# GpSimd set-up of the rounded identity and the bias row masks in a hand-synchronised four-layer GNN kernel: instruction order and waits

A Trainium2 kernel in raw Bass, reviewed for correctness before it was run.

## The reference

~~~python
import numpy as np
import jax
import jax.numpy as jnp
def _softmax(x, axis=-1):
    return jax.nn.softmax(x, axis=axis)
def _gelu(x):
    return jax.nn.gelu(x, approximate=True)
def _silu(x):
    return jax.nn.silu(x)
def _sigmoid(x):
    return jax.nn.sigmoid(x)
def _layernorm(x, axis=-1, eps=1e-05):
    m = jnp.mean(x, axis=axis, keepdims=True)
    v = jnp.var(x, axis=axis, keepdims=True)
    return (x - m) / jnp.sqrt(v + eps)
def _scatter_add(tgt, idx, src, axis=0):
    return tgt.at[idx].add(src)
def _segment_sum(src, seg, n):
    return jax.ops.segment_sum(src, seg, n)
kernel_name = 'mk_gnn_resnorm_d4_gnn_r8_18636d'
def setup_inputs(seed: int=0):
    np.random.seed(seed)
    _w = jnp.asarray
    def _rec_inputs():
        import jax
        import jax.numpy as jnp
        _gk = jax.random.key(seed)
        x = -0.0005207 + 1.001 * jax.random.normal(jax.random.fold_in(_gk, 1), (512, 512), jnp.float32)
        _s = jax.random.randint(jax.random.fold_in(_gk, 2), (4096,), 0, 512, jnp.int32)
        _d = jax.random.randint(jax.random.fold_in(_gk, 3), (4096,), 0, 512, jnp.int32)
        _loop = jnp.arange(512, dtype=jnp.int32)
        src = jnp.concatenate([_s, _d, _loop])
        dst = jnp.concatenate([_d, _s, _loop])
        _o = jnp.argsort(dst, stable=True)
        src = src[_o]
        dst = dst[_o]
        edge_type_4 = jax.random.randint(jax.random.fold_in(_gk, 13), (8704,), 0, 4, jnp.int32)
        edge_weight = jax.random.uniform(jax.random.fold_in(_gk, 14), (8704,), jnp.float32, 0.0, 0.999996)
        return (x, src, dst, edge_type_4, edge_weight)
    x, src, dst, edge_type_4, edge_weight = _rec_inputs()
    def _L0_gnn_setup():
        import jax, jax.numpy as jnp
        import numpy as np
        EMBED_DIM = 512
        NUM_HEADS = 8
        HEAD_DIM = EMBED_DIM // NUM_HEADS
        N = 512
        E = 16384
        EPS = 1e-05
        NEG = -1000000000.0
        def layer_norm(x, g, b):
            mu = jnp.mean(x, axis=-1, keepdims=True)
            var = jnp.mean(jnp.square(x - mu), axis=-1, keepdims=True)
            return (x - mu) * jax.lax.rsqrt(var + EPS) * g + b
        key = jax.random.key(seed)
        ks = jax.random.split(key, 12)
        D = EMBED_DIM
        s = 1.0 / np.sqrt(D)
        return {'x': jax.random.normal(ks[0], (N, D), jnp.float32), 'edge_index': jax.random.randint(ks[1], (2, E), 0, N, jnp.int64), 'edge_weight': jax.random.uniform(ks[2], (E,), jnp.float32), 'Wqkv': jax.random.normal(ks[3], (3 * D, D), jnp.float32) * s, 'bqkv': jnp.zeros((3 * D,), jnp.float32), 'Wo': jax.random.normal(ks[4], (D, D), jnp.float32) * s, 'bo': jnp.zeros((D,), jnp.float32), 'W1': jax.random.normal(ks[5], (D, D), jnp.float32) * s, 'b1': jnp.zeros((D,), jnp.float32), 'g1': jnp.ones((D,), jnp.float32), 'beta1': jnp.zeros((D,), jnp.float32), 'g2': jnp.ones((D,), jnp.float32), 'beta2': jnp.zeros((D,), jnp.float32)}
    _L0_gnn_all = _L0_gnn_setup()
    _L0_gnn_in = {k: v for k, v in _L0_gnn_all.items() if k in ('Wqkv', 'bqkv', 'Wo', 'bo', 'W1', 'b1', 'g1', 'beta1', 'g2', 'beta2')}
    del _L0_gnn_all
    def _L1_gnn_setup():
        import jax, jax.numpy as jnp
        import numpy as np
        N_NODES = 1250
        N_EDGES = 20000
        D_IN = 512
        D_OUT = 512
        key = jax.random.key(seed)
        k1, k2, k3 = jax.random.split(key, 3)
        x = jax.random.normal(k1, (N_NODES, D_IN), dtype=jnp.float32)
        W = jax.random.normal(k2, (D_IN, D_OUT), dtype=jnp.float32) * (1.0 / np.sqrt(D_IN))
        b = jnp.zeros((D_OUT,), dtype=jnp.float32)
        edge_index = jax.random.randint(k3, (2, N_EDGES), 0, N_NODES, dtype=jnp.int32)
        return {'x': x, 'W': W, 'b': b, 'edge_index': edge_index}
    _L1_gnn_all = _L1_gnn_setup()
    _L1_gnn_in = {k: v for k, v in _L1_gnn_all.items() if k in ('W', 'b')}
    del _L1_gnn_all
    def _L2_gnn_setup():
        import jax, jax.numpy as jnp
        import numpy as np
        N = 1250
        E = 20000
        DIM = 512
        R = 4
        EPS = 1e-05
        def layer_norm(h, w, b):
            mu = jnp.mean(h, axis=-1, keepdims=True)
            var = jnp.mean((h - mu) ** 2, axis=-1, keepdims=True)
            return (h - mu) * jax.lax.rsqrt(var + EPS) * w + b
        key = jax.random.key(seed)
        ks = jax.random.split(key, 12)
        s = 0.02
        inp = {'x': jax.random.normal(ks[0], (N, DIM), dtype=jnp.float32), 'edge_index': jax.random.randint(ks[1], (2, E), 0, N, dtype=jnp.int64), 'edge_type': jax.random.randint(ks[2], (E,), 0, R, dtype=jnp.int64), 'self_W': jax.random.normal(ks[3], (DIM, DIM), dtype=jnp.float32) * s, 'self_b': jnp.zeros((DIM,), dtype=jnp.float32), 'rel_W': jax.random.normal(ks[4], (R, DIM, DIM), dtype=jnp.float32) * s, 'rel_b': jnp.zeros((R, DIM), dtype=jnp.float32), 'ln1_w': jnp.ones((DIM,), dtype=jnp.float32), 'ln1_b': jnp.zeros((DIM,), dtype=jnp.float32), 'W1': jax.random.normal(ks[5], (DIM, 2 * DIM), dtype=jnp.float32) * s, 'b1': jnp.zeros((2 * DIM,), dtype=jnp.float32), 'W2': jax.random.normal(ks[6], (2 * DIM, DIM), dtype=jnp.float32) * s, 'b2': jnp.zeros((DIM,), dtype=jnp.float32), 'ln2_w': jnp.ones((DIM,), dtype=jnp.float32), 'ln2_b': jnp.zeros((DIM,), dtype=jnp.float32)}
        return inp
    _L2_gnn_all = _L2_gnn_setup()
    _L2_gnn_in = {k: v for k, v in _L2_gnn_all.items() if k in ('self_W', 'self_b', 'rel_W', 'rel_b', 'ln1_w', 'ln1_b', 'W1', 'b1', 'W2', 'b2', 'ln2_w', 'ln2_b')}
    del _L2_gnn_all
    def _L3_gnn_setup():
        import jax, jax.numpy as jnp
        import numpy as np
        N, E, DM, H, DFF = (2500, 80000, 512, 8, 256)
        DK = DM // H
        def _layernorm(x, g, b, eps=1e-05):
            mu = jnp.mean(x, axis=-1, keepdims=True)
            var = jnp.mean(jnp.square(x - mu), axis=-1, keepdims=True)
            return (x - mu) * jax.lax.rsqrt(var + eps) * g + b
        key = jax.random.key(seed)
        ks = jax.random.split(key, 12)
        s = 0.02
        h = jax.random.normal(ks[0], (N, DM), dtype=jnp.float32)
        src = jax.random.randint(ks[1], (E,), 0, N, dtype=jnp.int32)
        dst = jnp.sort(jax.random.randint(ks[2], (E,), 0, N, dtype=jnp.int32))
        return {'h': h, 'src': src, 'dst': dst, 'Wq': jax.random.normal(ks[3], (DM, DM), dtype=jnp.float32) * s, 'Wk': jax.random.normal(ks[4], (DM, DM), dtype=jnp.float32) * s, 'Wv': jax.random.normal(ks[5], (DM, DM), dtype=jnp.float32) * s, 'Wo': jax.random.normal(ks[6], (DM, DM), dtype=jnp.float32) * s, 'ln1_g': jnp.ones((DM,), jnp.float32), 'ln1_b': jnp.zeros((DM,), jnp.float32), 'ln2_g': jnp.ones((DM,), jnp.float32), 'ln2_b': jnp.zeros((DM,), jnp.float32), 'W1': jax.random.normal(ks[7], (DM, DFF), dtype=jnp.float32) * s, 'b1': jnp.zeros((DFF,), jnp.float32), 'W2': jax.random.normal(ks[8], (DFF, DM), dtype=jnp.float32) * s, 'b2': jnp.zeros((DM,), jnp.float32)}
    _L3_gnn_all = _L3_gnn_setup()
    _L3_gnn_in = {k: v for k, v in _L3_gnn_all.items() if k in ('Wq', 'Wk', 'Wv', 'Wo', 'ln1_g', 'ln1_b', 'ln2_g', 'ln2_b', 'W1', 'b1', 'W2', 'b2')}
    del _L3_gnn_all
    return {'x': x, 'src': src, 'dst': dst, 'edge_type_4': edge_type_4, 'edge_weight': edge_weight, 'L0_gnn_Wqkv': _L0_gnn_in['Wqkv'], 'L0_gnn_bqkv': _L0_gnn_in['bqkv'], 'L0_gnn_Wo': _L0_gnn_in['Wo'], 'L0_gnn_bo': _L0_gnn_in['bo'], 'L0_gnn_W1': _L0_gnn_in['W1'], 'L0_gnn_b1': _L0_gnn_in['b1'], 'L0_gnn_g1': _L0_gnn_in['g1'], 'L0_gnn_beta1': _L0_gnn_in['beta1'], 'L0_gnn_g2': _L0_gnn_in['g2'], 'L0_gnn_beta2': _L0_gnn_in['beta2'], 'L1_gnn_W': _L1_gnn_in['W'], 'L1_gnn_b': _L1_gnn_in['b'], 'L2_gnn_self_W': _L2_gnn_in['self_W'], 'L2_gnn_self_b': _L2_gnn_in['self_b'], 'L2_gnn_rel_W': _L2_gnn_in['rel_W'], 'L2_gnn_rel_b': _L2_gnn_in['rel_b'], 'L2_gnn_ln1_w': _L2_gnn_in['ln1_w'], 'L2_gnn_ln1_b': _L2_gnn_in['ln1_b'], 'L2_gnn_W1': _L2_gnn_in['W1'], 'L2_gnn_b1': _L2_gnn_in['b1'], 'L2_gnn_W2': _L2_gnn_in['W2'], 'L2_gnn_b2': _L2_gnn_in['b2'], 'L2_gnn_ln2_w': _L2_gnn_in['ln2_w'], 'L2_gnn_ln2_b': _L2_gnn_in['ln2_b'], 'L3_gnn_Wq': _L3_gnn_in['Wq'], 'L3_gnn_Wk': _L3_gnn_in['Wk'], 'L3_gnn_Wv': _L3_gnn_in['Wv'], 'L3_gnn_Wo': _L3_gnn_in['Wo'], 'L3_gnn_ln1_g': _L3_gnn_in['ln1_g'], 'L3_gnn_ln1_b': _L3_gnn_in['ln1_b'], 'L3_gnn_ln2_g': _L3_gnn_in['ln2_g'], 'L3_gnn_ln2_b': _L3_gnn_in['ln2_b'], 'L3_gnn_W1': _L3_gnn_in['W1'], 'L3_gnn_b1': _L3_gnn_in['b1'], 'L3_gnn_W2': _L3_gnn_in['W2'], 'L3_gnn_b2': _L3_gnn_in['b2']}
def reference(x, src, dst, edge_type_4, edge_weight, L0_gnn_Wqkv, L0_gnn_bqkv, L0_gnn_Wo, L0_gnn_bo, L0_gnn_W1, L0_gnn_b1, L0_gnn_g1, L0_gnn_beta1, L0_gnn_g2, L0_gnn_beta2, L1_gnn_W, L1_gnn_b, L2_gnn_self_W, L2_gnn_self_b, L2_gnn_rel_W, L2_gnn_rel_b, L2_gnn_ln1_w, L2_gnn_ln1_b, L2_gnn_W1, L2_gnn_b1, L2_gnn_W2, L2_gnn_b2, L2_gnn_ln2_w, L2_gnn_ln2_b, L3_gnn_Wq, L3_gnn_Wk, L3_gnn_Wv, L3_gnn_Wo, L3_gnn_ln1_g, L3_gnn_ln1_b, L3_gnn_ln2_g, L3_gnn_ln2_b, L3_gnn_W1, L3_gnn_b1, L3_gnn_W2, L3_gnn_b2):
    import jax
    import jax.numpy as jnp
    def _L0_gnn_ref(x, edge_index, edge_weight, Wqkv, bqkv, Wo, bo, W1, b1, g1, beta1, g2, beta2):
        import jax, jax.numpy as jnp
        import numpy as np
        EMBED_DIM = 512
        NUM_HEADS = 8
        HEAD_DIM = EMBED_DIM // NUM_HEADS
        N = 512
        E = 16384
        EPS = 1e-05
        NEG = -1000000000.0
        def layer_norm(x, g, b):
            mu = jnp.mean(x, axis=-1, keepdims=True)
            var = jnp.mean(jnp.square(x - mu), axis=-1, keepdims=True)
            return (x - mu) * jax.lax.rsqrt(var + EPS) * g + b
        n = x.shape[0]
        src, dst = (edge_index[0], edge_index[1])
        diag = jnp.arange(n)
        bias = jnp.full((n, n), NEG, dtype=x.dtype)
        bias = bias.at[diag, diag].set(0.0)
        bias = bias.at[dst, src].set(edge_weight.astype(x.dtype))
        qkv = x @ Wqkv.T + bqkv
        q, k, v = jnp.split(qkv, 3, axis=-1)
        q = q.reshape(n, NUM_HEADS, HEAD_DIM).transpose(1, 0, 2)
        k = k.reshape(n, NUM_HEADS, HEAD_DIM).transpose(1, 0, 2)
        v = v.reshape(n, NUM_HEADS, HEAD_DIM).transpose(1, 0, 2)
        scores = jnp.einsum('hnd,hmd->hnm', q, k) / np.sqrt(HEAD_DIM)
        scores = scores + bias[None, :, :]
        attn = jax.nn.softmax(scores, axis=-1)
        out = jnp.einsum('hnm,hmd->hnd', attn, v)
        out = out.transpose(1, 0, 2).reshape(n, EMBED_DIM)
        attn_out = out @ Wo.T + bo
        h = layer_norm(x + attn_out, g1, beta1)
        h = layer_norm(h + (h @ W1.T + b1), g2, beta2)
        return h
    def _L1_gnn_ref(x, W, b, edge_index):
        import jax, jax.numpy as jnp
        import numpy as np
        N_NODES = 1250
        N_EDGES = 20000
        D_IN = 512
        D_OUT = 512
        N = x.shape[0]
        self_loops = jnp.arange(N, dtype=edge_index.dtype)
        src = jnp.concatenate([edge_index[0], self_loops])
        dst = jnp.concatenate([edge_index[1], self_loops])
        ones = jnp.ones(src.shape[0], dtype=x.dtype)
        deg = jax.ops.segment_sum(ones, dst, num_segments=N)
        dinv_sqrt = jnp.where(deg > 0, jax.lax.rsqrt(deg), 0.0)
        norm = dinv_sqrt[src] * dinv_sqrt[dst]
        h = x @ W
        msgs = h[src] * norm[:, None]
        agg = jax.ops.segment_sum(msgs, dst, num_segments=N)
        return jax.nn.relu(agg + b)
    def _L2_gnn_ref(x, edge_index, edge_type, self_W, self_b, rel_W, rel_b, ln1_w, ln1_b, W1, b1, W2, b2, ln2_w, ln2_b):
        import jax, jax.numpy as jnp
        import numpy as np
        N = 1250
        E = 20000
        DIM = 512
        R = 4
        EPS = 1e-05
        def layer_norm(h, w, b):
            mu = jnp.mean(h, axis=-1, keepdims=True)
            var = jnp.mean((h - mu) ** 2, axis=-1, keepdims=True)
            return (h - mu) * jax.lax.rsqrt(var + EPS) * w + b
        n = x.shape[0]
        src, dst = (edge_index[0], edge_index[1])
        h_all = jnp.einsum('nd,rdf->nrf', x, rel_W) + rel_b
        msg = h_all[src, edge_type]
        agg = jax.ops.segment_sum(msg, dst, num_segments=n)
        deg = jax.ops.segment_sum(jnp.ones_like(dst, dtype=x.dtype), dst, num_segments=n)
        agg = agg / jnp.maximum(deg, 1.0)[:, None]
        h = x @ self_W + self_b + agg
        x1 = layer_norm(x + h, ln1_w, ln1_b)
        f = jax.nn.gelu(x1 @ W1 + b1, approximate=False) @ W2 + b2
        out = layer_norm(x1 + f, ln2_w, ln2_b)
        return out
    def _L3_gnn_ref(h, src, dst, Wq, Wk, Wv, Wo, ln1_g, ln1_b, ln2_g, ln2_b, W1, b1, W2, b2):
        import jax, jax.numpy as jnp
        import numpy as np
        N, E, DM, H, DFF = (2500, 80000, 512, 8, 256)
        DK = DM // H
        def _layernorm(x, g, b, eps=1e-05):
            mu = jnp.mean(x, axis=-1, keepdims=True)
            var = jnp.mean(jnp.square(x - mu), axis=-1, keepdims=True)
            return (x - mu) * jax.lax.rsqrt(var + eps) * g + b
        n = h.shape[0]
        q = (h @ Wq).reshape(n, H, DK)
        k = (h @ Wk).reshape(n, H, DK)
        v = (h @ Wv).reshape(n, H, DK)
        e = jnp.einsum('ehd,ehd->eh', k[src], q[dst]) / np.sqrt(DK).astype(np.float32)
        m = jax.ops.segment_max(e, dst, num_segments=n)
        ex = jnp.exp(e - m[dst])
        z = jax.ops.segment_sum(ex, dst, num_segments=n)
        attn = ex / z[dst]
        a = jax.ops.segment_sum(attn[:, :, None] * v[src], dst, num_segments=n)
        a = a.reshape(n, DM)
        o = a @ Wo
        x = _layernorm(h + o, ln1_g, ln1_b)
        f = jax.nn.relu(x @ W1 + b1) @ W2 + b2
        return _layernorm(x + f, ln2_g, ln2_b)
    edge_index = jnp.stack([src, dst])
    x = _layernorm(x + _L0_gnn_ref(x, edge_index, edge_weight, L0_gnn_Wqkv, L0_gnn_bqkv, L0_gnn_Wo, L0_gnn_bo, L0_gnn_W1, L0_gnn_b1, L0_gnn_g1, L0_gnn_beta1, L0_gnn_g2, L0_gnn_beta2), axis=-1)
    x = _layernorm(x + _L1_gnn_ref(x, L1_gnn_W, L1_gnn_b, edge_index), axis=-1)
    x = _layernorm(x + _L2_gnn_ref(x, edge_index, edge_type_4, L2_gnn_self_W, L2_gnn_self_b, L2_gnn_rel_W, L2_gnn_rel_b, L2_gnn_ln1_w, L2_gnn_ln1_b, L2_gnn_W1, L2_gnn_b1, L2_gnn_W2, L2_gnn_b2, L2_gnn_ln2_w, L2_gnn_ln2_b), axis=-1)
    x = _layernorm(x + _L3_gnn_ref(x, src, dst, L3_gnn_Wq, L3_gnn_Wk, L3_gnn_Wv, L3_gnn_Wo, L3_gnn_ln1_g, L3_gnn_ln1_b, L3_gnn_ln2_g, L3_gnn_ln2_b, L3_gnn_W1, L3_gnn_b1, L3_gnn_W2, L3_gnn_b2), axis=-1)
    return x
_drawn_inputs = setup_inputs
def setup_inputs(seed=0):
    import zlib
    import numpy as np
    out = dict(_drawn_inputs(seed))
    spreads = {'L0_gnn_bqkv': (0.0, 0.1),
     'L0_gnn_bo': (0.0, 0.1),
     'L0_gnn_b1': (0.0, 0.1),
     'L0_gnn_g1': (1.0, 0.2),
     'L0_gnn_beta1': (0.0, 0.1),
     'L0_gnn_g2': (1.0, 0.2),
     'L0_gnn_beta2': (0.0, 0.1),
     'L1_gnn_b': (0.0, 0.1),
     'L2_gnn_self_b': (0.0, 0.1),
     'L2_gnn_rel_b': (0.0, 0.318),
     'L2_gnn_ln1_w': (1.0, 0.2),
     'L2_gnn_ln1_b': (0.0, 0.1),
     'L2_gnn_b1': (0.0, 0.432),
     'L2_gnn_b2': (0.0, 0.1),
     'L2_gnn_ln2_w': (1.0, 0.2),
     'L2_gnn_ln2_b': (0.0, 0.1),
     'L3_gnn_ln1_g': (1.0, 0.2),
     'L3_gnn_ln1_b': (0.0, 0.1),
     'L3_gnn_ln2_g': (1.0, 0.2),
     'L3_gnn_ln2_b': (0.0, 0.1),
     'L3_gnn_b1': (0.0, 0.739),
     'L3_gnn_b2': (0.0, 0.1)}
    factors = {'L3_gnn_Wq': 8.0, 'L3_gnn_Wk': 8.0}
    for name, (base, spread) in spreads.items():
        noise = np.random.default_rng([zlib.crc32(name.encode()), seed]).standard_normal(out[name].shape)
        drawn = base * np.exp(spread * noise) if base else spread * noise
        out[name] = jnp.asarray(drawn.astype(out[name].dtype))
    for name, factor in factors.items():
        out[name] = (out[name] * factor).astype(out[name].dtype)
    return out
~~~

## The kernel before

This version failed with a data race:

~~~text
RaceCondition: Serialization hazard (Pool instruction with Q7 core 0 reading SBUF partitions 32-47 then Pool instruction with Q7 core 2 reading SBUF partitions 32-47): the earlier instruction is Pool instruction #25 and engine Pool is only synchronized with Pool instructions through #23 when the current instruction issues; two Q7 cores both reading, or both writing, the same 16 SBUF partitions at the same time can corrupt data and hang the Pool engine (seen on trn2 hardware). Make the Pool engine wait for the earlier instruction's completion before it issues the current one.
Earlier instruction:
I-301 :  PL TensorScalarPtr out=[dt.float32r@masks_set+16512:[[512, 2], [1, 128]]] in=[dt.float32@ident_set+4096:[[128, 2], [1, 128]], 0, 1] op0=AluOpType.mult reverse0=False op1=AluOpType.add reverse1=False apply_transpose=False is_tensor_scalar_addr=False is_scalar_tensor_tensor=False is_tensor_tensor_scan=False negate_second_output=False  update:S[masks_ready]++1
Current instruction:
I-304 :  PL TensorScalarPtr out=[dt.float32r@ident_r_set:[[128, 128], [1, 128]]] in=[dt.float32@ident_set:[[128, 128], [1, 128]], 1] op0=AluOpType.mult reverse0=False op1=AluOpType.bypass reverse1=False apply_transpose=False is_tensor_scalar_addr=False is_scalar_tensor_tensor=False is_tensor_tensor_scan=False negate_second_output=False  update:S[masks_ready]++1
~~~

Parts that the change does not touch are left out, as marked.

~~~python
from contextlib import ExitStack
import numpy as np
import concourse.bass as bass
from concourse import mybir
F32, F32R = mybir.dt.float32, mybir.dt.float32r
F16, BF16 = mybir.dt.float16, mybir.dt.bfloat16
I32, U32, I16 = mybir.dt.int32, mybir.dt.uint32, mybir.dt.int16
ALU = mybir.AluOpType
ACT = mybir.ActivationFunctionType
AX_X = mybir.AxisListType.X
P = 128
N = 512
D = 512
T = N // P
K = D // P
E = 8704
CHUNKS = E // P
WINDOW = 3
GROUP = 4
CELLS = N * N
HEADS = 8
HD = D // HEADS
ITEMS = HEADS * T
RING = 4
TBLOCKS = CHUNKS // RING
CBLOCKS = (8, 9)
FIRST_PLACED = 2
BASE = 4736.0
MIDDLE = 2304.0
ROUND = 12582912.0
MASK = 1e9
OUT_OF_RANGE = float(2 ** 20)
EPS = 1e-5
WSLOTS = 3
SP = 6
# ... lines 36 to 38 left out
EXACT = 4096
assert E < 3 * (EXACT + 1)
WEIGHTS = ([("w0_q", K, D), ("w0_k", K, D), ("w0_v", K, D), ("w0_o", K, D), ("w0_1", K, D), ("w1", K, D), ("w2_self", K, D)]
# ... lines 42 to 44 left out
W = {name: n for n, (name, _, _) in enumerate(WEIGHTS)}
QUARTERS = [(n, k) for n, (name, ks, _) in enumerate(WEIGHTS) for k in range(ks) if name != "w0_k"]
# ... lines 47 to 96 left out
PLAN = psum_plan()
LOWS_AT = {**{6 + 4 * f: (0, [f]) for f in range(K)}, **{22 + 8 * f: (2, [f]) for f in range(K)}}
PAIR = 2 * T
BATCHES = ITEMS // 4
# ... lines 101 to 103 left out
W_LAST = {"w0_q": ("q0", 3), "w0_k": ("k0", 3), "w0_v": ("v0", 3), "w0_o": ("o0", 3), "w0_1": ("f0", 3), "w1": ("g1", 3),
          "w2_self": ("self2", 3), **{f"w2_rel{r}": ("msg", r, 3) for r in range(4)}, "w2_1a": ("hid2", 3), "w2_1b": ("hid2", 7), "w2_2a": ("f2", 3), "w2_2b": ("f2", 3),
          "w3_q": ("q3", 3), "w3_k": ("k3", 3), "w3_v": ("v3", 3), "w3_o": ("o3", 3), "w3_1": ("hid3", 3), "w3_2": ("f3", 3)}
def build(nc, x0, x0t, row_ids_d, edges, edge_rows, edge_w, weights, rows_of, cols_of, rel_b, ident_d, iota_d, later_d, out):
    keys_dram = nc.dram_tensor("edge_keys", (1, E), F32, kind="Internal").ap()
    counts_dram = nc.dram_tensor("count_rows", (T * T * P, N), I16, kind="Internal").ap()
    bias_dram = nc.dram_tensor("edge_bias", (CELLS, 1), F32, kind="Internal").ap()
    by_tile = lambda d: d.rearrange("(i p n) o -> p i (n o)", i=T, p=P)
    with ExitStack() as ctx:
        def sb(name, shape, dt):
            return ctx.enter_context(nc.sbuf_tensor(name, shape, dt))
        def region(*phases):
            made = {}
            for phase in phases[:-1]:
                with ExitStack() as c:
                    for name, shape, dt in phase:
                        made[name] = c.enter_context(nc.sbuf_tensor(name, shape, dt))
# ... lines 121 to 123 left out
        def sem(name):
            return ctx.enter_context(nc.semaphore(name))
        bank = [ctx.enter_context(nc.psum_tensor(f"bank{b}", [P, 512], F32)) for b in range(8)]
        ident = sb("ident", [P, P], F32)
        early = region([("iota", [P, 2 * N], F16)], [("call_b", [P, 2, N], I16)])
        iota = early["iota"]
        ident_r = sb("ident_r", [P, P], F32R)
        const = sb("const", [P, 4], F32)
        ef = sb("ef", [P, 3, CHUNKS], F32)
# ... lines 133 to 155 left out
        wraw = sb("wraw", [P, 3, D], F32)
        nbias = sb("nbias", [P, T, N], F32)
        xh = region([("keyb", [P, E + (WINDOW - 1) * P], F32)],
                    [("gap7", [P, 24 * 256], F32), ("ql", [P, K, N], F32R)],
                    [("counth3", [P, T, N], F32R)],
                    [("counts", [P, 2, 2, T, N], I16), ("x", [P, T, D], F32), ("h", [P, T, D], F32),
                     ("rel_rows", [P, D], F32), ("deg_rows", [P, N], F32)])
        counth3 = xh["counth3"]
        keyb, counts, x, h, rel_rows, deg_rows, ql = (xh[k] for k in ("keyb", "counts", "x", "h", "rel_rows", "deg_rows", "ql"))
        yk = region([("kl", [P, K, N], F32R)], [("y", [P, T, D], F32)])
        kl, y = yk["kl"], yk["y"]
        th = sb("th", [P, K, N], F32R)
        tl = sb("tl", [P, K, N], F32R)
        pars = region([("gap9", [P, 4 * D], F32), ("call_a", [P, 2, N], I16)], [("par", [P, 5, D], F32)])
        par, call_of = pars["par"], (pars["call_a"], early["call_b"])
        add2 = sb("add2", [P, D], F32R)
        second = sb("second", [P, 1], F32)
        ab = region([("ei", [P, 3, CHUNKS], I32), ("er", [CHUNKS, 2, P], I32), ("row_key", [CHUNKS, P], F32),
                     ("minus", [P, P], BF16), ("offset", [P, N], BF16)],
                    [("gap4", [P, 8 * 256], F32), ("whole", [P, 2, N], F32), ("rows", [P, D], F32), ("gap5", [P, 2 * 256], F32), ("counts0", [P, 2, 2, T, N], I16)],
                    [("rowh1", [P, T, D], F32R), ("rowl1", [P, T, D], F32R)],
                    [("rel_add", [P, 4, D], F32), ("gap6", [P, 8 * 256], F32), ("counth", [P, T, N], F32R),
                     ("unit", [P, P], F32R), ("lost", [P, N], F32R), ("picked", [P, D], F32R), ("count_row", [P, N], I16),
                     ("chosen", [P, 2 * T * T + P], F32R), ("ranked", [P, T * T], F32R), ("rank_of", [P, 2, T * T], F32),
                     ("rank_sum", [P, 2], F32), ("half", [P, 2], F32), ("rank_r", [P, 2], F32R)],
                    [("gap", [P, 24 * 256], F32), ("hidden", [P, 4, N], F32)],
                    [("qh", [P, K, N], F32R), ("kh", [P, K, N], F32R), ("v", [P, T, D], F32), ("sp", [P, 4, N], F32)])
        cc = region([("hot", [P, RING, 3, N], BF16), ("packed", [P, 8, N], F32), ("later", [P, WINDOW * P], F16), ("eq", [P, GROUP, WINDOW * P], F16)],
                    [("gap10", [P, T, N], F32), ("cph", [P, T, N], F32R), ("cpl", [P, T, N], F32R), ("waste", [P, N], F32)],
                    [("hidh", [P, 8, N], F32R), ("hidl", [P, 8, N], F32R)],
                    [("msgh", [P, 2, T, D], F32R), ("msgl", [P, 2, T, D], F32R)],
                    [("probT", [P, 4, T, N], F32)])
        hidden, rows, whole, counts0, minus, offset = (ab[k] for k in ("hidden", "rows", "whole", "counts0", "minus", "offset"))
        waste = {False: cc["waste"], True: ab["gap"][:, 0:N]}
        qh, kh, v = (ab[k] for k in ("qh", "kh", "v"))
        sp = [ab["sp"][:, n, :] for n in range(4)] + [rel_rows, deg_rows]
        rowh1, rowl1, rel_add, counth = (ab[k] for k in ("rowh1", "rowl1", "rel_add", "counth"))
        unit, lost, picked, count_row, chosen, ranked, rank_of, rank_sum, half_sum, rank_r = (ab[k] for k in (
            "unit", "lost", "picked", "count_row", "chosen", "ranked", "rank_of", "rank_sum", "half", "rank_r"))
        hot, packed, cph, cpl = (cc[k] for k in ("hot", "packed", "cph", "cpl"))
        later, eq = cc["later"], cc["eq"]
        ei, er, row_key = ab["ei"], ab["er"], ab["row_key"]
        msgh, msgl, hidh, hidl, probT = (cc[k] for k in ("msgh", "msgl", "hidh", "hidl", "probT"))
        full = [sem(f"full{b}") for b in range(8)]
        free = [sem(f"free{b}") for b in range(8)]
        s = {n: sem(n) for n in (
            "ld_edge", "ld_rows", "ld_ew", "ld_iota", "ld_later", "ld_ident", "ld_xt", "ld_x", "ld_w0", "ld_w1", "ld_w2", "cast0", "cast1", "w_low", "ld_rel", "ld_cols",
            "dve_chain", "act_chain", "pool_chain", "ld_k", "k_high", "k_low", "row_keys", "keys_stored", "dups", "placed", "dups_done", "w_high",
            "centre_set", "hot_ready", "hot_used1", "hot_used2",
            "x_high", "x_low", "res_ready", "rows_clear", "ld_bias", "add2_ready", "bias_init", "bias_cleared", "bias_loaded",
            "hi_ready", "unpacked", "q_high", "k_high2", "q_ready", "k_ready", "v_ready", "exped", "inverse", "scaled",
            "th_ready", "const_ready", "call_summed", "counts_back", "log_in", "log_ready", "root", "dinv",
            "bias3_ready", "masks_ready", "cph_ready", "cpl_ready", "rowh_ready", "rowl_ready", "counth_ready", "ld_ids", "counts_stored", "rows_ranked", "rows_cleared", "rows_summed", "rows_chosen", "row_found", "row_loaded", "row_high", "lost_ready", "picked_ready",
            "msg_added", "msgh_ready", "msgl_ready", "msg_used", "hidh_ready", "hidl_ready", "end_normed", "stored")}
        summed = [sem(f"summed{L}") for L in range(10)]
        dev = [sem(f"dev{L}") for L in range(10)]
        shifted = [sem(f"shifted{L}") for L in range(10)]
        normed = [sem(f"normed{L}") for L in range(10)]
        ld_keys = [sem(f"ld_keys{k}") for k in range(4)]
        scattered = [sem(f"scattered{k}") for k in range(WINDOW)]
        ld_par = [sem(f"ld_par{k}") for k in range(5)]
        def wait_full(eng, name):
            b, n = PLAN[name]
            eng.wait_ge(full[b], n + 1)
        def wait_freed(eng, name):
            b, n = PLAN[name]
            eng.wait_ge(free[b], n + 1)
        def frees(ins, name):
            ins.then_inc(free[PLAN[name][0]], 1)
            return ins
        def ps(name):
            return bank[PLAN[name][0]]
        def chainer(eng, semaphore):
            count = [0]
            def link(ins):
                count[0] += 1
                ins.then_inc(semaphore, 1)
                eng.wait_ge(semaphore, count[0])
            return link
        block = ctx.enter_context(nc.Block())
        def piece(n, k):
            name, _, width = WEIGHTS[n]
            return weights[name][k * P:(k + 1) * P, :]
        @block.sync
        def _(sp_):
            eng = sp_
            eng.dma_start(ei[:], edges.rearrange("a p c -> p a c")).then_inc(s["ld_edge"], 16)
            eng.dma_start(iota[:], iota_d.to_broadcast([P, 2 * N])).then_inc(s["ld_iota"], 16)
            eng.dma_start(er[:], edge_rows.rearrange("a c p -> c a p")).then_inc(s["ld_rows"], 16)
            eng.dma_start(later[:], later_d).then_inc(s["ld_later"], 16)
            eng.dma_start(ew[:], edge_w).then_inc(s["ld_ew"], 16)
            eng.dma_start(ident[:], ident_d).then_inc(s["ld_ident"], 16)
            eng.wait_ge(s["rows_clear"], 1)
            for n, name in enumerate(("b0_o", "b0_1", "b2_self", "b2_2")):
                eng.dma_start(rows[32 * n:32 * n + 2, :], rows_of[name].to_broadcast([2, D])).then_inc(s["ld_bias"], 16)
            eng.dma_start(y[:], x0t.rearrange("(k p) n -> p k n", p=P)).then_inc(s["ld_xt"], 16)
            def load_par(slot, name):
                eng.dma_start(par[:, slot, :], rows_of[name].to_broadcast([P, D])).then_inc(ld_par[slot], 16)
            def raw(q):
                n, k = QUARTERS[q]
                if q >= 3:
                    eng.wait_ge(s["w_low"], q - 2)
                width = WEIGHTS[n][2]
                eng.dma_start(wraw[:, q % 3, 0:width], piece(n, k)).then_inc(s[f"ld_w{q % 3}"], 16)
            for q in range(3):
                raw(q)
            eng.dma_start(cols[:], cols_of).then_inc(s["ld_cols"], 16)
            eng.dma_start(row_ids[:], row_ids_d).then_inc(s["ld_ids"], 16)
            raw(3)
            eng.wait_ge(s["x_low"], K)
            eng.dma_start(y[:], weights["w0_k"].rearrange("(k p) n -> p k n", p=P)).then_inc(s["ld_k"], 16)
            for q in range(4, 7):
                raw(q)
            for slot, name in ((0, "b0_v"), (1, "c0_2"), (2, "g0_1"), (3, "c0_1")):
                eng.dma_start(par[:, slot, :], rows_of[name].to_broadcast([P, D])).then_inc(ld_par[slot], 16)
            raw(7)
            eng.wait_ge(s["dups_done"], 1)
            for k in range(WINDOW):
                eng.wait_ge(scattered[k], 16 * len(range(k, CHUNKS, WINDOW)))
            eng.dma_start(nbias[:], by_tile(bias_dram)).then_inc(s["bias_loaded"], 16)
            eng.wait_ge(s["bias_loaded"], 16)
            eng.dma_start(x[:], x0.rearrange("(i p) d -> p i d", p=P)).then_inc(s["ld_x"], 16)
            eng.wait_ge(s["unpacked"], 16)
            eng.dma_start(counts_dram.rearrange("(b p) n -> p b n", p=P), counts[:].rearrange("p a c t n -> p (a c t) n")).then_inc(s["counts_stored"], 16)
            for q in range(8, len(QUARTERS)):
                if q == QUARTERS.index((6, 3)):
                    eng.wait_ge(s["cph_ready"], T)
                    eng.wait_ge(s["cpl_ready"], T)
                    load_par(4, "g0_2")
                    eng.wait_ge(s["res_ready"], T)
                    load_par(1, "b1")
                    eng.wait_ge(normed[0], T)
                    load_par(2, "g2_1")
                    load_par(3, "c2_1")
                    wait_freed(eng, ("v0", 3))
                    load_par(0, "g2_2")
                    eng.wait_ge(summed[2], T)
                    load_par(4, "c2_2")
                raw(q)
                if q == QUARTERS.index((7, 0)):
                    wait_full(eng, ("z1", K - 1))
                    for r in range(4):
                        eng.dma_start(rel_add[:, r, :], rel_b[r:r + 1, :].to_broadcast([P, D])).then_inc(s["ld_rel"], 16)
            for i in range(T):
                if i < T - 2:
                    eng.wait_ge(normed[9], i + 1)
                else:
                    eng.wait_ge(s["end_normed"], i - 1)
                eng.dma_start(out.rearrange("(i p) d -> p i d", p=P)[:, i, :], x[:, i, :]).then_inc(s["stored"], 16)
            eng.wait_ge(s["stored"], 16 * T)
        @block.gpsimd
        def _(pool):
            link = chainer(pool, s["pool_chain"])
            def cast(n):
                name, ks, width = WEIGHTS[n]
                if n >= WSLOTS:
                    before = WEIGHTS[n - WSLOTS][0]
                    wait_full(pool, W_LAST[before])
                pool.dma_start(wh[n % WSLOTS][:, 0:ks, 0:width], weights[name].rearrange("(k p) d -> p k d", p=P)).then_inc(s[f"cast{n % 2}"], 16)
            def low(n, parts=None):
                _, ks, width = WEIGHTS[n]
                if n >= 3:
                    pool.wait_ge(s[f"cast{n % 2}"], 16 * (n // 2 - (0 if n % 2 else 1)))
                for k in range(ks) if parts is None else parts:
                    q = QUARTERS.index((n, k))
                    pool.wait_ge(s[f"ld_w{q % 3}"], 16 * (q // 3 + 1))
                    if n < 3:
                        pool.wait_ge(s["w_high"], q + 1)
                    pool.tensor_tensor(wl[n % WSLOTS][:, k, 0:width], wraw[:, q % 3, 0:width], wh[n % WSLOTS][:, k, 0:width],
                                       ALU.subtract).then_inc(s["w_low"], 1)
            pool.memset(minus[:], -18.0).then_inc(s["centre_set"], 1)
            pool.memset(offset[:], 4736.0).then_inc(s["centre_set"], 1)
            pool.wait_ge(s["centre_set"], 2)
            pool.memset(offset[0:4, :], 4768.0).then_inc(s["centre_set"], 1)
            pool.memset(rows[:], 0.0).then_inc(s["rows_clear"], 1)
            def scale_rows(a, base, mask, work):
                for m in range(ITEMS):
                    p, i, e, hd = item(m)
                    c = base + m
                    pool.wait_ge(s["inverse"], c + 1)
                    pool.tensor_scalar(sp[m % SP][:], sp[m % SP][:], scale[:, c:c + 1], 1.0 if mask is None else mask(i), ALU.mult, ALU.mult)\
                        .then_inc(s["scaled"], 1)
                    if m in work:
                        low(*work[m])
            def next_residual(a, slot):
                wait_full(pool, ("score", a, ITEMS - 1))
                for i in range(T):
                    pool.tensor_tensor(y[:, i, :], x[:, i, :], par[:, slot, :], ALU.add).then_inc(s["res_ready"], 1)
            pool.wait_ge(s["hot_ready"], 2)
            pool.memset(nbias[:], -8.0 * MASK).then_inc(s["bias_init"], 1)
            pool.wait_ge(s["bias_init"], 1)
            for i in range(T):
                link(pool.affine_select(out=nbias[:, i, :], in_=nbias[:, i, :], pattern=[[-1, N]], compare_op=ALU.not_equal,
                                        fill=0.0, base=P * i, channel_multiplier=1))
            pool.dma_start(by_tile(bias_dram), nbias[:]).then_inc(s["bias_cleared"], 16)
            for f in range(K):
                pool.wait_ge(s["x_high"], f + 1)
                pool.wait_ge(s["hot_ready"], RING + 1 + f)
                pool.tensor_tensor(tl[:, f, :], y[:, f, :], th[:, f, :], ALU.subtract).then_inc(s["x_low"], 1)
            pool.wait_ge(s["ld_ident"], 16)
            for n in range(4):
                link(pool.tensor_scalar(masks[:, n, :], ident[:], 0.0, None, ALU.mult))
            for n in range(4):
                rows_ = slice(32 * n, 32 * n + 2)
                pool.tensor_scalar(masks[rows_, n, :], ident[rows_, :], 0.0, 1.0, ALU.mult, ALU.add).then_inc(s["masks_ready"], 1)
            pool.tensor_scalar(ident_r[:], ident[:], 1.0, None, ALU.mult).then_inc(s["masks_ready"], 1)
            pool.wait_ge(s["bias_cleared"], 16)
            for c in range(CHUNKS):
                if c in LOWS_AT:
                    low(*LOWS_AT[c])
                if c % 2 == 0:
                    pool.wait_ge(s["placed"], c // 2 + 1)
                if c >= WINDOW:
                    pool.wait_ge(scattered[c % WINDOW], 16 * (c // WINDOW))
                pool.indirect_dma_start(out=bias_dram, out_offset=bass.IndirectOffsetOnAxis(ap=cell_at[:, c:c + 1], axis=0),
                                        in_=ew[:, c:c + 1], in_offset=None,
                                        bounds_check=CELLS - 1, oob_is_err=False).then_inc(scattered[c % WINDOW], 16)
            cast(3)
            cast(4)
            cast(5)
            scale_rows(0, 0, None, {3 + 7 * j // 3: (n, [f]) for j, (n, f) in enumerate((n, f) for n in (3, 4, 5) for f in range(K))})
            pool.wait_ge(s["ld_x"], 16)
            pool.wait_ge(ld_par[1], 16)
            next_residual(0, 1)
            pool.wait_ge(s["ld_ids"], 16)
            pool.wait_ge(s["ld_ident"], 16)
            wait_full(pool, ("mix", 0, HEADS // 2 - 1))
            link(pool.tensor_scalar(rank_of[:, 0, :], row_sum[:], float(EXACT), None, ALU.is_gt))
            link(pool.tensor_scalar(unit[:], ident[:], 0.0, 1.0, ALU.mult, ALU.add))
            pool.tensor_tensor(ranked[:], rank_of[:, 0, :], row_ids[:], ALU.mult).then_inc(s["rows_ranked"], 1)
            for i in range(T):
                pool.tensor_scalar(lost[:, i * P:(i + 1) * P], ident[:], 0.0, None, ALU.mult).then_inc(s["rows_cleared"], 1)
            pool.tensor_scalar(chosen[:, 0:P], ident[:], 0.0, None, ALU.mult).then_inc(s["rows_cleared"], 1)
            pool.tensor_scalar(chosen[:, P:], ident[:, 0:2 * T * T], 0.0, None, ALU.mult).then_inc(s["rows_cleared"], 1)
            cast(6)
            cast(7)
            def normalise(L, i):
                c = 4 * L + i
                pool.wait_ge(shifted[L], i + 1)
                pool.tensor_scalar(x[:, i, :], h[:, i, :], neg[:, c:c + 1], rstd[:, c:c + 1], ALU.add, ALU.mult).then_inc(normed[L], 1)
            for i in range(T):
                normalise(2, i)
            pool.wait_ge(s["rowl_ready"], T)
            low(6)
            low(7)
            cast(8)
            pool.wait_ge(normed[3], T)
            low(8)
            cast(9)
            low(9)
            pool.wait_ge(s["row_found"], 1)
            pool.wait_ge(s["counts_stored"], 16)
            pool.indirect_dma_start(out=count_row[0:2, :], out_offset=None, in_=counts_dram,
                                    in_offset=bass.IndirectOffsetOnAxis(ap=row_at[0:2, 0:1], axis=0),
                                    bounds_check=T * T * P - 1, oob_is_err=False).then_inc(s["row_loaded"], 16)
            cast(10)
            low(10)
            cast(11)
            low(11)
            cast(12)
            low(12)
            pool.wait_ge(s["bias3_ready"], T)
            pool.wait_ge(ld_par[4], 32)
            for i in range(T):
                pool.tensor_tensor(y[:, i, :], x[:, i, :], par[:, 4, :], ALU.add).then_inc(s["res_ready"], 1)
            cast(13)
            pool.wait_ge(normed[4], T)
            low(13)
            cast(14)
            low(14)
            cast(15)
            low(15)
            cast(16)
            cast(17)
            pool.wait_ge(normed[6], T)
            low(16)
            low(17)
            cast(18)
            low(18)
            cast(19)
            cast(20)
            scale_rows(3, ITEMS, lambda i: deg[:, 4, i:i + 1],
                       {4 + 3 * j: (n, [f]) for j, (n, f) in enumerate([(19, 0), (19, 1), (19, 2), (19, 3), (20, 0), (20, 1)])})
            pool.wait_ge(ld_par[1], 48)
            next_residual(3, 1)
            for i in range(T - 2):
                normalise(9, i)
        @block.tensor
        def _(pe):
            def begin(name):
                b, n = PLAN[name]
                if n:
                    pe.wait_ge(free[b], n)
            def finish(mm, name):
                mm.then_inc(full[PLAN[name][0]], 1)
            def bias(name, n):
                begin(name)
                pe.matmul(ps(name)[:], masks[:, n, :], add2[:], start=True, stop=False)
            def half_columns(name, w, count, t, src, ln, late):
                w_ready(w)
                for part in range(2):
                    cut = slice(2 * P * part, 2 * P * (part + 1))
                    turned(t, 2 * part)(0)
                    turned(t, 2 * part + 1)(0)
                    for f in range(count):
                        if part == 0:
                            begin((name, f))
                        for k in range(K):
                            weight_h, weight_l = w_tile(w, f)(k)
                            target = ps((name, f))[:, cut]
                            pe.matmul(target, weight_l, th[:, k, cut], start=k == 0, stop=False)
                            pe.matmul(target, weight_h, tl[:, k, cut], start=False, stop=False)
                            mm = pe.matmul(target, weight_h, th[:, k, cut], start=False, stop=k == K - 1)
                        if part == 1:
                            finish(mm, (name, f))
                        elif f in late:
                            turn(t, src, ln, late[f])
            def product(name, left, right, ks=K, start=True, stop=True, ready=None):
                for k in range(ks):
                    if ready is not None:
                        ready(k)
                    (ah, al), (bh, bl) = left(k), right(k)
                    pe.matmul(ps(name)[:], al, bh, start=start and k == 0, stop=False)
                    pe.matmul(ps(name)[:], ah, bl, start=False, stop=False)
                    mm = pe.matmul(ps(name)[:], ah, bh, start=False, stop=stop and k == ks - 1)
                return mm
            def w_ready(n):
                pe.wait_ge(s["w_low"], QUARTERS.index((n, WEIGHTS[n][1] - 1)) + 1)
            def w_tile(n, c=None):
                def get(k):
                    cut = slice(0, WEIGHTS[n][2]) if c is None else slice(c * P, (c + 1) * P)
                    return wh[n % WSLOTS][:, k, cut], wl[n % WSLOTS][:, k, cut]
                return get
            def t_tile(i=None):
                cut = slice(0, N) if i is None else slice(i * P, (i + 1) * P)
                return lambda k: (th[:, k, cut], tl[:, k, cut])
            def chunk(c, total_c, sweep, slot, names, last):
                pe.wait_ge(s["hot_ready"], total_c)
                for n, name in enumerate(names):
                    i, kind = n % T, n // T
                    mm = pe.matmul(ps(name)[:], hot[:, slot, 0, i * P:(i + 1) * P], hot[:, slot, 1 + kind, :],
                                   start=False, stop=last, skip_group_check=True)
                    if last:
                        finish(mm, name)
                if not last:
                    mm.then_inc(s[f"hot_used{sweep}"], 1)
            def sweep(w, blocks, before, names):
                for name in names:
                    begin(name)
                    pe.matmul(ps(name)[:], minus[:], offset[:], start=True, stop=False, skip_group_check=True)
                for slot in range(RING):
                    chunk(slot, before + slot + 1, w, slot, names, False)
                with pe.Fori(1, blocks - 1) as b:
                    for slot in range(RING):
                        chunk(None, b * RING + (before + slot + 1), w, slot, names, False)
                c = (blocks - 1) * RING
                if w == 1:
                    for slot in range(RING):
                        chunk(c + slot, before + c + slot + 1, w, slot, names, slot == RING - 1)
                else:
                    for slot in range(RING - 2):
                        chunk(c + slot, before + c + slot + 1, w, slot, names, False)
                    pe.wait_ge(s["hot_ready"], before + c + RING)
                    for n, name in enumerate(names):
                        i, kind = n % T, n // T
                        for slot in range(RING - 2, RING):
                            mm = pe.matmul(ps(name)[:], hot[:, slot, 0, i * P:(i + 1) * P], hot[:, slot, 1 + kind, :],
                                           start=False, stop=slot == RING - 1, skip_group_check=True)
                        finish(mm, name)
            def columns(name, w, ready, ks=K, n=K):
                if w != W["w0_k"]:
                    w_ready(w)
                ready(0)
                for f in range(n):
                    begin((name, f))
                    finish(product((name, f), w_tile(w, f), t_tile(), ks), (name, f))
            def rows(name, w, ready, ks=K):
                w_ready(w)
                for i in range(T):
                    ready(i)
                    begin((name, i))
                    finish(product((name, i), t_tile(i), w_tile(w), ks), (name, i))
            def row_tile(name, i, w, add, ready):
                bias((name, i), add)
                finish(product((name, i), t_tile(i), w_tile(w), K, start=False, ready=ready), (name, i))
            def turn(t, src, ln, i):
                pe.wait_ge(normed[ln], i + 1)
                begin((f"turn{t}", i))
                for f in range(K):
                    mm = pe.transpose(ps((f"turn{t}", i))[:, f * P:(f + 1) * P], src[:, i, f * P:(f + 1) * P], ident[:])
                finish(mm, (f"turn{t}", i))
            def turned(t, i):
                return lambda k: wait_freed(pe, (f"turn{t}", i)) if k == 0 else None
            def mixed(a, i):
                return lambda k: wait_freed(pe, ("mix", a, k)) if i == 0 else None
            def attention(a, base):
                first, v_done = 4 * (a // 3), 4 * (a // 3 + 1)
                for b in range(BATCHES + 2):
                    for q in (2 * b, 2 * b + 1):
                        if q >= ITEMS // 2:
                            break
                        if q % T == 0:
                            pe.wait_ge(s["q_ready"], first + q // T + 1)
                            pe.wait_ge(s["k_ready"], first + q // T + 1)
                        for part, (left, right) in enumerate(((ql, kh), (qh, kl), (qh, kh))):
                            for m in (2 * q, 2 * q + 1):
# ... lines 562 to 569 left out
                    for t in range(4 * b - 4, 4 * b):
                        if 0 <= t < ITEMS:
                            pe.wait_ge(s["scaled"], base + t + 1)
                            begin(("probT", a, t))
                            for j in range(T):
                                mm = pe.transpose(ps(("probT", a, t))[:, j * P:(j + 1) * P], sp[t % SP][:, j * P:(j + 1) * P], ident[:])
                            finish(mm, ("probT", a, t))
                    quarters = [(p, j) for p in range(HEADS // 2) for j in range(T) if min(2 * p + 3 + j // 2, BATCHES + 1) == b]
# ... lines 578 to 601 left out
            pe.wait_ge(s["add2_ready"], 2)
            pe.wait_ge(s["masks_ready"], 5)
            w_ready(3)
            for i in range(T):
# ... lines 606 to 608 left out
            for i in range(T):
                begin(("countsT", i))
                pe.wait_ge(s["cpl_ready"], T)
                for j in range(T):
                    target, cut = ps(("countsT", i))[:, j * P:(j + 1) * P], slice(i * P, (i + 1) * P)
                    pe.matmul(target, cpl[:, j, cut], ident_r[:], start=True, stop=False)
                    mm = pe.matmul(target, cph[:, j, cut], ident_r[:], start=False, stop=True)
                finish(mm, ("countsT", i))
            w_ready(4)
# ... lines 618 to 1029 left out
        def _(dve):
# ... lines 1031 to 1137 left out
            for slot in range(RING):
                dve.wait_ge(s["hot_used1"], FIRST_PLACED * RING + slot - RING + 1)
                build_chunk(FIRST_PLACED * RING + slot, slot)
                if slot == 1:
                    dve.wait_ge(s["ld_ident"], 16)
                    link(dve.tensor_reduce(second[:], ident[:, 1::32], AX_X, ALU.add))
                    link(dve.tensor_scalar(second[:], second[:], -1.0, None, ALU.mult))
                if slot == 2:
# ... lines 1146 to 1225 left out
            def call_sum(half):
# ... lines 1227 to 1230 left out
                for i in (2 * half, 2 * half + 1):
                    cut = slice(i * P, (i + 1) * P)
                    dve.tensor_tensor(to[:, i % 2, cut], to[:, i % 2, cut], ident[:], ALU.add).then_inc(s["call_summed"], 1)
            dve.wait_ge(s["unpacked"], 16)
            call_sum(1)
# ... lines 1236 to 1428 left out
            def mask_of(i):
                cut = slice(i * P, (i + 1) * P)
                link(dve.tensor_tensor(nbias[:, i, cut], nbias[:, i, cut], ident[:], ALU.subtract))
                dve.tensor_scalar(y[:, i, :], nbias[:, i, :], 1.0, None, ALU.max).then_inc(s["log_in"], 1)
                link(dve.tensor_scalar(nbias[:, i, :], nbias[:, i, :], 0.5, -8.0 * MASK, ALU.is_lt, ALU.mult))
# ... lines 1434 to 1541 left out
def kernel(**inputs):
# ... lines 1543 to 1546 left out
    def give(name, a):
        a = np.ascontiguousarray(a)
        arrays[name] = a
        return nc.dram_tensor(name, a.shape, mybir.dt.from_np(a.dtype), kind="ExternalInput").ap()
# ... lines 1551 to 1584 left out
    out = nc.dram_tensor("result", (N, D), F32, kind="ExternalOutput").ap()
# ... lines 1586 to 1592 left out
~~~

## The change

GpSimd prepares two constants for TensorE: `ident_r`, the identity in float32r, and `masks`, four matrices each with two rows of ones that pick a bias row pair out of `add2`. The full-height copy `ident_r` now runs first and is waited for. Each two-row write that starts at partition 0, 32, 64 or 96 is then followed by its own wait. No Pool instruction is issued while another Q7 core still works on the same partitions, and TensorE still sees five increments of `masks_ready`.

~~~diff
--- before.py
+++ after.py
@@ -352,14 +352,16 @@
                 pool.wait_ge(s["x_high"], f + 1)
                 pool.wait_ge(s["hot_ready"], RING + 1 + f)
                 pool.tensor_tensor(tl[:, f, :], y[:, f, :], th[:, f, :], ALU.subtract).then_inc(s["x_low"], 1)
             pool.wait_ge(s["ld_ident"], 16)
+            pool.tensor_scalar(ident_r[:], ident[:], 1.0, None, ALU.mult).then_inc(s["masks_ready"], 1)
+            pool.wait_ge(s["masks_ready"], 1)
             for n in range(4):
                 link(pool.tensor_scalar(masks[:, n, :], ident[:], 0.0, None, ALU.mult))
             for n in range(4):
                 rows_ = slice(32 * n, 32 * n + 2)
                 pool.tensor_scalar(masks[rows_, n, :], ident[rows_, :], 0.0, 1.0, ALU.mult, ALU.add).then_inc(s["masks_ready"], 1)
-            pool.tensor_scalar(ident_r[:], ident[:], 1.0, None, ALU.mult).then_inc(s["masks_ready"], 1)
+                pool.wait_ge(s["masks_ready"], n + 2)
             pool.wait_ge(s["bias_cleared"], 16)
             for c in range(CHUNKS):
                 if c in LOWS_AT:
                     low(*LOWS_AT[c])
~~~

## The check

The check is the build for the chip, then a run in the instruction-level simulator with its race detector on. The run must end, and the outputs must be finite and agree with the reference within bounds. The ways it can end:

A. it passes
B. a data race: two accesses to the same memory (SBUF, PSUM or DRAM) that nothing orders, a PSUM bank conflict among them
C. a semaphore race: a wait that different increments can meet, or an increment or clear that is not ordered with a wait and can change what the wait sees
D. deadlock or hang: instructions wait on each other for ever, whether the build finds the cycle, the simulator stops, or the run times out
E. NaN or inf turns up in an output or on the way
F. wrong values: finite, but they differ from the reference by more than the check allows
G. a read of memory that was never written or still holds another tile's data, or an access out of bounds
H. the build refuses the kernel: no space, an operand or instruction that the hardware rules do not allow, or a check of the builder such as low-precision accumulation
I. the chip stops the program with an error

## The review, before the run

**The reported hazard.** The tool showed the two-row instruction on partitions 32–33 running on Q7 core 0. The full-height `ident_r` instruction then read partitions 32–47 on core 2.

**The order after the change**
- `ident_r` is full height, as are the `tl` subtractions before it. Core k keeps partitions 16k to 16k+15, so no partition group changes core.
- `pool.wait_ge(s["masks_ready"], 1)` covers `ident_r`.
- The four `masks[:, n, :]` clears go through `link`, which waits after each one. No full-height instruction is open when the first two-row write issues.
- Two-row writes: write n raises `masks_ready` to n+2 and `pool.wait_ge(s["masks_ready"], n + 2)` follows. The waits are 2, 3, 4, 5. After n=3 nothing is open, so the full-height `low(...)` inside the chunk loop is safe.
- The clear and the later write of ones touch the same bytes of `masks`, for n = 1, 2 and 3 from different cores. The `link` wait orders them.

**Counts.** `masks_ready` receives 1 + 4 = 5, as before, and TensorE's `pe.wait_ge(s["masks_ready"], 5)` still matches. In the code shown only Pool increments it. Each Pool wait asks for exactly the total issued so far, so no other increment can meet it early. `pool_chain` keeps its count.

**Deadlock.** The new waits are on Pool's own instructions, already issued. `ident_r` still stands behind `pool.wait_ge(s["ld_ident"], 16)`, and `ld_ident` has a single DMA. No cross-engine wait moved.

**Readers and storage.** `ident_r` has its own allocation outside the regions. The reads shown are the `countsT` matmuls, after the wait for 5. Writing it earlier disturbs nothing.

**Other partial-height Pool work.** The whole gpsimd block is visible. `offset[0:4, :]` starts at partition 0, stays on core 0, and follows a wait for `centre_set` 2. `count_row[0:2, :]` is the destination of an indirect DMA, behind `row_found` and `counts_stored`. `rank_of`, `unit`, `lost`, `chosen`, `normalise` and `scale_rows` are all full height. No second compute instruction of the faulty shape exists.

**Shapes and numerics.** The operands are those already built: `ident*1` in float32r, `ident*0`, and `ident*0+1`. The values are exactly 0 and 1. The earlier version reached simulation, so a build refusal is unlikely.

**Least trusted place.** It lies outside the change and beyond the point where the earlier run stopped. `cast(3)`, `cast(4)` and `cast(5)` are issued in a row. Casts 3 and 5 both add 16 to `cast1`, and Pool does not wait for cast 3 before issuing cast 5. The gate of cast 5 is `("v0", 3)`, which does not depend on cast 3.

`low(3)` later waits for `cast1` ≥ 16, and partial increments of both DMAs could meet that. The Trainium skill's page DMA: Bandwidth & Descriptors warns of exactly this sharing. Whether the detector treats two Pool-queue DMAs as ordered cannot be read from the code. The other later casts that share a semaphore are separated by a `low` that waits for the earlier one.

The omitted VectorE and ScalarE code is also unexercised after the early stop. It could hold an unrelated race or a numeric miss, but nothing visible shows one.

The edit closes the reported hazard and opens no new one. The remaining risk is in later code that the earlier failure hid.

Chances: A 65%, B 13%, C 10%, D 2%, E 1%, F 5%, G 2%, H 1%, I 1%.

Forecast: A

## The result

The version failed with a semaphore race.

~~~text
SemaphoreRace: Pool (I-653) waits for semaphore $128 cast1 >= 16, which can be met by Pool (I-639) (incremented it to 16) and also by Pool (I-643) (incremented it to 32): on hardware the wait may pass after either.
~~~

## The repair

A later version passed the same check. Against the failing version:

~~~diff
--- before.py
+++ after.py
@@ -331,18 +331,20 @@
             def scale_rows(a, base, mask, work):
                 for m in range(ITEMS):
                     p, i, e, hd = item(m)
                     c = base + m
                     pool.wait_ge(s["inverse"], c + 1)
                     pool.tensor_scalar(sp[m % SP][:], sp[m % SP][:], scale[:, c:c + 1], 1.0 if mask is None else mask(i), ALU.mult, ALU.mult)\
                         .then_inc(s["scaled"], 1)
                     if m in work:
                         low(*work[m])
+                    if a == 0 and m == 11:
+                        cast(5)
             def next_residual(a, slot):
                 wait_full(pool, ("score", a, ITEMS - 1))
                 for i in range(T):
                     pool.tensor_tensor(y[:, i, :], x[:, i, :], par[:, slot, :], ALU.add).then_inc(s["res_ready"], 1)
             pool.wait_ge(s["hot_ready"], 2)
             pool.memset(nbias[:], -8.0 * MASK).then_inc(s["bias_init"], 1)
             pool.wait_ge(s["bias_init"], 1)
             for i in range(T):
                 link(pool.affine_select(out=nbias[:, i, :], in_=nbias[:, i, :], pattern=[[-1, N]], compare_op=ALU.not_equal,
@@ -368,19 +370,18 @@
                 if c % 2 == 0:
                     pool.wait_ge(s["placed"], c // 2 + 1)
                 if c >= WINDOW:
                     pool.wait_ge(scattered[c % WINDOW], 16 * (c // WINDOW))
                 pool.indirect_dma_start(out=bias_dram, out_offset=bass.IndirectOffsetOnAxis(ap=cell_at[:, c:c + 1], axis=0),
                                         in_=ew[:, c:c + 1], in_offset=None,
                                         bounds_check=CELLS - 1, oob_is_err=False).then_inc(scattered[c % WINDOW], 16)
             cast(3)
             cast(4)
-            cast(5)
             scale_rows(0, 0, None, {3 + 7 * j // 3: (n, [f]) for j, (n, f) in enumerate((n, f) for n in (3, 4, 5) for f in range(K))})
             pool.wait_ge(s["ld_x"], 16)
             pool.wait_ge(ld_par[1], 16)
             next_residual(0, 1)
             pool.wait_ge(s["ld_ids"], 16)
             pool.wait_ge(s["ld_ident"], 16)
             wait_full(pool, ("mix", 0, HEADS // 2 - 1))
             link(pool.tensor_scalar(rank_of[:, 0, :], row_sum[:], float(EXACT), None, ALU.is_gt))
             link(pool.tensor_scalar(unit[:], ident[:], 0.0, 1.0, ALU.mult, ALU.add))
~~~

## Which parts matter

Each of these was run through the same check:

- only the part of the repair at lines 340 to 340 (from `def next_residual(a, slot):`) of the failing version: failed with a semaphore race, as before
- only the part of the repair at lines 377 to 377 (from `cast(5)`) of the failing version: deadlocked ("DeadlockException: Deadlock detected! / simulate(): machine quiescent with 14 timeline(s) still parked — deadlock: /   core 0 I-117: parked on SemWait { wait: SyncWait { sync_type: semaphore, id: 129, ant_name: Some("w_low"), wait_mode: sem_ge_imm, wait_value: Some(17), wait_reg: None }, receive_overhead_ns: 0 }")

## Why

**The lines.** `cast(n)` adds 16 to `s[f"cast{n % 2}"]`. On Pool three casts stand in a row:

`cast(3)`, `cast(4)`, `cast(5)`

Casts 3 and 5 both count on `cast1`. Between them Pool waits only for TensorE results, through `wait_full(pool, W_LAST[before])`. For `cast(5)` that is `("v0", 3)`. Nothing between them waits for `cast(3)` itself.

**The arithmetic.** `low(n)` waits for `16 * (n // 2 - (0 if n % 2 else 1))`. For n=3 that is `cast1` ≥ 16, and for n=5 it is `cast1` ≥ 32. The `work` keys `3 + 7 * j // 3` are 3, 5, 7, 10 for `low(3, ...)`, 12, 14, 17, 19 for `low(4, ...)`, and 21, 24, 26, 28 for `low(5, ...)`. When Pool reaches the first `low(3, ...)`, the increments of casts 3 and 5 are both issued, 32 in all, and the wait asks for 16.

This is the tool's message. In the Pool code shown only n=3 gives `cast1 >= 16`, so I-653 is one of the four `low(3, ...)` waits; which one is not counted out. I-639, which brought the semaphore to 16, is `cast(3)`. I-643, which brought it to 32, is `cast(5)`.

The `ident_r` and `masks` edit has no part in this. The three casts and the `work` table are the same before and after it. The earlier run stopped at I-304, ahead of them, and the Pool core hazard is not what this run reports.

**The repair.** Two places act together.
- `cast(5)` is removed from the row.
- `if a == 0 and m == 11: cast(5)` issues it inside `scale_rows`. The last `low(3, ...)` is at m=10 and the first `low(5, ...)` at m=21. `a == 0` keeps the second call, `scale_rows(3, ...)`, from issuing it again.

All four waits for 16 now come before the second increment exists, so only `cast(3)` can meet them. This cures the fault: a passed wait means that `cast(3)` has landed in full. The next user of `cast1`, `cast(7)`, stands after `scale_rows`, so the waits for 32 are also met by one history only.

**The partial runs.**
- Adding only the conditional cast fails as before, because the early `cast(5)` is still there.
- Removing only the early one deadlocks. In Pool's code `low(5, [0])` at m=21 waits for `cast1` ≥ 32. The next increment, `cast(7)`, stands later in the same stream, so Pool never reaches it. `w_low` then stands at 16, from quarters 0 to 15. In the sync block `raw(q)` waits for `w_low` ≥ q − 2, which is 17 for q=19. The holder is Pool's unfinished `low(5, [0])`, which would have made that increment. I-117's wait for 17 fits `raw(19)`; the waits of `w_ready` ask for multiples of 4 at these counts.

**Not settled.** How often the two transfers really overlap is not shown. Four waits on `inverse` (m = 0 to 3) also stand before the first `low(3, ...)`. A separate semaphore for `cast(5)` would be another remedy (not run).

## On a chip

It could do harm: the Trainium skill's DMA page says that the 16 engines finish independently and that two in-flight DMAs on one semaphore have let a wait pass with stale data on trn2. Here `low(3, ...)` could subtract a partly old `wh[0]` and leave a wrong `wl`. That this kernel's timing reaches that overlap is not shown.

## The review in hindsight

The review named the cause and chose another letter. It wrote that "Casts 3 and 5 both add 16 to `cast1`, and Pool does not wait for cast 3 before issuing cast 5", and that "partial increments of both DMAs could meet that". It then gave C 10% and A 65%.

The step that went wrong is "Whether the detector treats two Pool-queue DMAs as ordered cannot be read from the code." That left a possible excuse open, although the DMA page it cited says that nothing orders DMAs across the 16 engines. It ended with "The remaining risk is in later code that the earlier failure hid", and did not let its own finding decide the forecast.

Its test for `masks_ready` was that a wait must ask for exactly the total issued so far. Applied to `cast1`, the same test gives 16 asked against 32 issued, which matches the description of letter C. The kernel's own practice pointed the same way: `scattered[k]` is one semaphore per in-flight slot, and `raw(q)` is gated by `w_low` before `ld_w{q % 3}` is used again.

Its account of the edited lines agrees with the result.

## What to carry to other kernels

When two DMAs count on one semaphore, compare each wait with everything that may already have been issued on that semaphore when the wait is reached. If the total is larger than the value waited for, check whether either increment can meet it; repairs to consider are issuing the second DMA once every wait for the first has passed, on whichever engine that wait stands, or giving it its own semaphore. When moving the DMA, keep it ahead of its own wait in the same stream, or that stream blocks itself. After a fix for an early stop, count the waits in the code the earlier run never reached.
